# A change to a kernel

A Trainium2 kernel in raw Bass. Each change is traced through the code before it is run; then its result is given, and at the end why.

## The inputs

The reference program's inputs, by name, type and shape:

~~~text
L0_attn_x: float32 [16, 512, 128]
L0_attn_W_in: float32 [128, 512]
L0_attn_W_xp: float32 [256, 129]
L0_attn_W_B: float32 [64, 256]
L0_attn_W_C: float32 [64, 256]
L0_attn_W_out: float32 [256, 128]
L0_attn_D: float32 [256]
L0_attn_A_log: float32 []
L0_ffn_Wg: float32 [8, 128]
L0_ffn_ln_scale: float32 [8, 128]
L0_ffn_ln_bias: float32 [8, 128]
L0_ffn_W1: float32 [8, 128, 32]
L0_ffn_b1: float32 [8, 32]
L0_ffn_W2: float32 [8, 32, 128]
L0_ffn_b2: float32 [8, 128]
L1_attn_Wq: float32 [1024, 128]
L1_attn_Wk: float32 [1024, 128]
L1_attn_Wv: float32 [128, 128]
L1_attn_Wdl: float32 [192, 128]
L1_attn_Wdt: float32 [16, 128]
L1_attn_Wout: float32 [128, 128]
L1_attn_A_log: float32 [16]
L1_attn_dt_bias: float32 [16]
L1_attn_Lp: float32 [16, 12]
L1_attn_ln_g: float32 [128]
L1_attn_ln_b: float32 [128]
L1_ffn_wf: float32 [128, 128]
L1_ffn_uf: float32 [128, 128]
L1_ffn_bf: float32 [128]
L1_ffn_wi: float32 [128, 128]
L1_ffn_ui: float32 [128, 128]
L1_ffn_bi: float32 [128]
L1_ffn_wc: float32 [128, 128]
L1_ffn_uc: float32 [128, 128]
L1_ffn_bc: float32 [128]
L1_ffn_wo: float32 [128, 128]
L1_ffn_uo: float32 [128, 128]
L1_ffn_bo: float32 [128]
L1_ffn_in_c: float32 [128]
~~~

## The kernel

This version passes the check below. Parts that the changes do not touch are left out, as marked.

~~~python
import numpy as np
B, T, D = 16, 512, 128
TILES = T // 128
INNER, STATE = 256, 64
E, HID = 8, 32
H, HS, HD = 16, 64, 8
LEVELS = 10
CHUNK = 32
NODES = 32
EPS = 1e-5
BIG = 1e30
def _weight_columns():
# ... lines 13 to 26 left out
def _offsets(columns):
    at, out = 0, {}
# ... lines 29 to 32 left out
def build(nc, x, weights, consts, out):
# ... lines 34 to 38 left out
    wat, wwidth = _offsets(_weight_columns())
    cat, cwidth = _offsets(_const_columns())
    with ExitStack() as ctx:
        def sb(name, cols, dt=fp32, rows=128):
            return ctx.enter_context(nc.sbuf_tensor(name, [rows, cols], dt))
# ... lines 44 to 48 left out
        W = sb("W", kept)
        K = sb("K", cwidth)
        def w(name, a=0, b=None, rows=128):
            at, width = wat[name]
# ... lines 53 to 55 left out
        def k(name, a=0, b=None, rows=128):
            at, width = cat[name]
            return K[0:rows, at + a:at + (width if b is None else b)]
        def tile(t, n, width=128):
            return t[:, n * width:(n + 1) * width]
# ... lines 61 to 66 left out
        GT = sb("GT", H * 128)
# ... lines 68 to 97 left out
        x1 = sb("x1", T)
# ... lines 99 to 105 left out
        xn1 = sb("xn1", T)
# ... lines 107 to 109 left out
        lam = sb("lam", TILES * 160)
        x1Th = sb("x1Th", T, fp32r)
        x1Tl = sb("x1Tl", T, fp32r)
        cgt = sb("cgt", 64)
# ... lines 114 to 120 stand in the diff
        lam_own = sb("lam_own", 64 * 6)
        member = sb("member", NODES)
        left_t = sb("left_t", 128)
# ... lines 124 to 126 left out
        vp = sb("vp", 2048)
        vbd = sb("vbd", TILES * 512)
        rs = sb("rs", 2048)
        ms = sb("ms", 2048)
        nodes = ms
        yt, ytT, ob = rs[:, 0:T], rs[:, T:2 * T], skip
        tf, ti, tg = ms[:, 0:T], ms[:, T:2 * T], rs[:, 3 * T:4 * T]
# ... lines 134 to 136 left out
        cell = sb("cell", T)
        hx_dram = nc.dram_tensor("hx_scratch", (B, 128, T), fp32, kind="Internal").ap()
        res_dram = nc.dram_tensor("res_scratch", (B, 128, T), fp32, kind="Internal").ap()
        res = sb("res", T)
        WQ, WK = w("Wq"), w("Wk")
        POOL_ADDS = 9
        spare = sb("spare", 2 * T)
# ... lines 144 to 152 stand in the diff
        names = """ident_loaded front_loaded products_loaded consts_loaded heads_loaded loaded folded setup_ps setup_ev bias_ready G_ps G_ready Gh_ready Gl_ready gates_xh_ready gates_xl_ready
            x_loaded st0_ready mv0_ready ln0_steps r0_ready vr_steps q0_ready rr_ready xn_ready xh_ready
            xnT_ps xhT_ps xnT_ready xhT_ready logit_ps top1_steps ohT_ready delta_ps sp0_steps delta_ready decay0_ready
# ... lines 156 to 160 left out
            lev_diff lev_neg e4_ready alpha_steps beta_ready vp_ready r_ps r_copied m_ps m_copied
            gx_ps gx_copied cgrow_ready diff_ready diff_abs decay_ready own_steps lamx_ready nodes_ready nodesT_ready
            s_ps lam_ps dlam_ready w_ready vbd_zero vbd_ready y1_ps ym_ready y2_ps lev_ps lev_ready levsum_ready
            yt_ready ytT_ps ytT_ready wo_ps ob_ready st2_ready mv2_ready ln2_ready r2_ready n_ready
            res_init skip_ready ng_ready res_ready res_stored f_ps i_ps g_ps tf_ready ti_ready tg_ready ig_ready c_ready
            cp_ps cp_ready end_loaded0 end_loaded1 end_loaded2 end_sum end_tanh end_add end_pool_add end_stored""".split()
        R = {n: sem(n) for n in names}
        def later(i, n=0):
            return not (isinstance(i, int) and i == 0 and n == 0)
        def view(ap, spec, **sizes):
            return ap.rearrange(spec, **sizes)
        def spread(ap, shape):
            return ap.broadcast_to(shape)
# ... lines 174 to 183 left out
        def _(sp):
            def first():
                load_x(0)
                heads, rest, front = wat["Wq"][0], cat["sel6"][0], wat["Wvdw"][0]
                sp.dma_start(K[:, 0:rest], consts[:, 0:rest]).then_inc(R["ident_loaded"], 16)
                sp.dma_start(W[:, 0:front], weights[:, 0:front]).then_inc(R["front_loaded"], 16)
                sp.dma_start(gx[:, 0:heads - kept], weights[:, kept:heads]).then_inc(R["products_loaded"], 16)
                sp.dma_start(K[:, rest:cwidth], consts[:, rest:cwidth]).then_inc(R["consts_loaded"], 16)
                sp.dma_start(gx[:, heads - kept:wwidth - kept], weights[:, heads:wwidth]).then_inc(R["heads_loaded"], 16)
                sp.dma_start(W[:, front:kept], weights[:, front:kept]).then_inc(R["loaded"], 16)
            def load_x(j):
                if later(j):
                    sp.wait_ge(R["x1_ready"], j)
# ... lines 197 to 201 left out
            def store_hx(i):
                sp.wait_ge(R["vdw_ready"], 4 * i + 4)
                sp.dma_start(view(row(hx_dram, i), "p (k d) -> p k d", d=D),
                             view(vdw[:, :], "p (k c) -> p k c", k=TILES)[:, :, 304:432]).then_inc(R["hx_stored"], 16)
            def store_res(i):
                sp.wait_ge(R["res_ready"], i + 1)
                sp.dma_start(row(res_dram, i), res[:, :]).then_inc(R["res_stored"], 16)
            def load(group, hx, rs):
                for b in range(*hx):
                    sp.dma_start(end_hx[b], row(hx_dram, b)).then_inc(R[f"end_loaded{group}"], 16)
                for b in range(*rs):
                    sp.dma_start(end_res[b], row(res_dram, b)).then_inc(R[f"end_loaded{group}"], 16)
# ... lines 214 to 219 left out
            def store(b, end_view, src):
                sp.dma_start(view(out[b], "(k p) d -> p k d", p=128)[:, end_view], view(src, "p (k d) -> p k d", d=D)[:, end_view])\
                    .then_inc(R["end_stored"], 16)
            def last():
                sp.wait_ge(R["res_stored"], 16 * (B - 2))
                sp.wait_ge(R["hx_stored"], 16 * (B - 1))
# ... lines 226 to 236 stand in the diff
                    store(b, whole, end_hx[b])
                for b in range(POOL_ADDS, B - 1):
                    sp.wait_ge(R["end_add"], b + 1 - POOL_ADDS)
                    store(b, whole, end_hx[b])
                for half in range(2):
                    sp.wait_ge(R["end_add"], B - POOL_ADDS + 1 + half)
                    store(B - 1, slice(2 * half, 2 * half + 2), end_hx[B - 1])
                sp.wait_ge(R["end_stored"], 16 * (B + 1))
            schedule(sp, first, stages, last)
        @block.tensor
        def _(pe):
            def delta_weights():
                pe.wait_ge(R["front_loaded"], 16)
                pe.wait_ge(R["products_loaded"], 16)
                for q in range(2):
                    mm = pe.matmul(P1[1][:, 0:128], w("WinT", 128 * q, 128 * q + 128),
                                   spread(w("wdelta", q, q + 1), [128, 128]), start=(q == 0), stop=(q == 1))
# ... lines 254 to 274 left out
            def fold_heads(order, m):
                bank = (0, 1, 3, 4)[order % 4]
# ... lines 277 to 285 left out
                for a in range(4):
                    h = 4 * g + a
                    rows, cols = slice(HS * (h // 8), HS * (h // 8) + HS), slice(D * (h % 8), D * (h % 8) + D)
# ... lines 289 to 339 left out
            def logits(j):
# ... lines 341 to 345 left out
                pe.matmul(P0[2][0:32, :], w("WgT"), xnT[:, :], start=True, stop=True).then_inc(R["logit_ps"], 1)
            def deltas(j):
                pe.matmul(P0[0][:, :], Mdelta[:, :], xnT[:, :], start=True, stop=True).then_inc(R["delta_ps"], 1)
            def project(j, bank, free, value, lhs, done):
                pe.wait_ge(R[free], value)
                pe.matmul(P0[bank][:, :], lhs, xnT[:, :], start=True, stop=True).then_inc(R[done], 1)
# ... lines 352 to 398 left out
            def values(j):
                pe.wait_ge(R["x1T_ready"], j + 1)
                for n, free in enumerate(("dlam_ready", "ym_ready", "yt_ready", "x1Th_ready")):
                    if n == 0 and not later(j):
                        pe.wait_ge(R["G_ready"], 8)
                    if n == 3:
                        pe.wait_ge(R[free], j + 1)
                    elif later(j):
                        pe.wait_ge(R[free], 4 * j)
                    pe.matmul(P1[(2 + n) % 5][:, 0:VDW], tile(x1T, n), w("Wvdw"), start=True, stop=True)\
                        .then_inc(R["vdw_ps"], 1)
            def heads(i, a, b):
                for h in range(a, b):
                    if h < 4:
                        pe.wait_ge(R["vdw_ready"], 4 * i + h + 1)
                    else:
                        pe.wait_ge(R["gx_copied"], 16 * i + h - 2)
                    if h == 0:
                        pe.wait_ge(R["x1Tl_ready"], i + 1)
                    if not later(i) and h % 8 == 0:
                        pe.wait_ge(R["Gl_ready"], h // 8 + 1)
                    pe.matmul(head_bank(h)[:, :], tile(Gl, h), x1Th[:, :], start=True, stop=False)
                    pe.matmul(head_bank(h)[:, :], tile(Gh, h), x1Tl[:, :], start=False, stop=False)
                    pe.matmul(head_bank(h)[:, :], tile(Gh, h), x1Th[:, :], start=False, stop=True).then_inc(R["gx_ps"], 1)
            def running_sums(i):
# ... lines 424 to 426 left out
                for n in range(1, TILES):
                    mm = pe.matmul(P1[2][:, H * n:64], spread(ones[:, 0:1], [128, 128]), g[:, 0:64 - H * n],
                                   start=False, stop=(n == TILES - 1))
                mm.then_inc(R["cgT_ps"], 1)
            def left_ends(i):
# ... lines 432 to 434 left out
                pe.matmul(P1[2][:, 192:224], k("sel_last"),
                          view(cgt[:, :], "p (a b h) -> p a b h", a=2, b=2)[:, :, 0, :], start=True, stop=True)
                pe.matmul(P1[2][:, 224:240], k("sel_last"), cgt[:, 16:32], start=True, stop=True)\
# ... lines 438 to 456 stand in the diff
                    pe.wait_ge(R["G_ready"], 8)
                for g in range(4):
                    if g == 3:
                        pe.wait_ge(R["m_copied"], 4 * i + 1)
                    bank = P1[(4, 0, 3, 4)[g]]
                    for a in range(4):
                        h = 4 * g + a
                        mm = pe.matmul(bank[:, 120 * a:120 * a + 120], tile(GT, h),
                                       view(rs[:, 0:1920], "p (n c) -> p n c", c=128)[:, :, HD * h:HD * h + HD],
                                       start=True, stop=True)
                    mm.then_inc(R["m_ps"], 1)
            def pair_scores(i, n):
                if n == 0:
                    if later(i):
                        pe.wait_ge(R["ob_ready"], i)
                    pe.wait_ge(R["gx_copied"], 16 * i + 16)
                else:
                    pe.wait_ge(R["w_ready"], 4 * i + n)
                for c in range(4):
                    mm = pe.matmul(P1[1][32 * c:32 * c + 32, :], x1T[:, 128 * n + 32 * c:128 * n + 32 * c + 32],
                                   view(gx[:, :], "p (h t) -> p h t", h=H)[:, :, 128 * n + 32 * c:128 * n + 32 * c + 32],
                                   start=True, stop=True)
                mm.then_inc(R["s_ps"], 1)
# ... lines 480 to 486 left out
            def levels(i, n):
                pe.wait_ge(R["m_copied"], 4 * i + 4)
                if n > 0:
                    pe.wait_ge(R["lev_ready"], 4 * i + n)
                node = lambda a: tile(ms, a)
# ... lines 492 to 499 stand in the diff
            def chunk_values(i, n):
                if n > 0:
# ... lines 502 to 505 left out
                for g in range(4):
                    at = 512 * n + 128 * g
                    mm = pe.matmul(tile(P1[3], g), pair[:, at:at + 128], vbd[:, at:at + 128], start=True, stop=True)
# ... lines 509 to 529 left out
            def recurrence(i, j, n):
                if n == 0:
                    pe.wait_ge(*((R["c_ready"], i) if later(i) else (R["gates_xl_ready"], 1)))
                    if j is None:
                        pe.wait_ge(R["x1Tl_ready"], i + 1)
                free, done = ("g0_ready", "g1_ready", "x1_ready")[n], ("f_ps", "i_ps", "g_ps")[n]
                pe.wait_ge(R[free], B if j is None else j + 1)
                pe.matmul(P0[n][:, :], tile(gates_xl, n), x1Th[:, :], start=True, stop=False)
                pe.matmul(P0[n][:, :], tile(gates_xh, n), x1Tl[:, :], start=False, stop=False)
                pe.matmul(P0[n][:, :], tile(gates_xh, n), x1Th[:, :], start=False, stop=False)
                pe.matmul(P0[n][:, :], w("gates_c", 128 * n, 128 * n + 128), cell[:, :],
                          start=False, stop=True).then_inc(R[done], 1)
            def stages(i, j):
                if i is not None:
# ... lines 544 to 553 stand in the diff
                    logits(j)
                    deltas(j)
                if i is not None:
                    left_ends(i)
                    heads(i, 8, 12)
                if j is not None:
                    scan_x(j)
                if i is not None:
                    heads(i, 12, 14)
                if j is not None:
                    scan_b(j)
                if i is not None:
                    heads(i, 14, H)
# ... lines 567 to 607 left out
                if i is not None:
                    chunk_values(i, 3)
                    if j is not None:
                        recurrence(i, j, 0)
                        recurrence(i, j, 1)
                if j is not None:
                    turn_x1(j)
                if i is not None:
                    chunk_sums(i, 3)
                    if j is not None:
                        recurrence(i, j, 2)
# ... lines 619 to 623 left out
            def cell_out():
                pe.wait_ge(R["c_ready"], B)
                pe.wait_ge(R["tf_ready"], B)
                for n in range(TILES):
                    mm = pe.matmul(tile(P0[0], n), tile(cell, n), w("uo"), start=True, stop=True)
# ... lines 629 to 641 stand in the diff
                left_halves(i)
                pair_levels(i, 0)
                node_matrices(i)
# ... lines 645 to 658 left out
        def _(act):
# ... lines 660 to 665 left out
            def scan_weights():
                for n, dst in enumerate((MB, MC)):
                    act.wait_ge(R["setup_ps"], 4 + n)
                    act.activation(dst[:, :], P1[2 - n][:, 0:256], ACT.Copy).then_inc(R["setup_ev"], 1)
# ... lines 670 to 673 left out
            def heads_high_part():
                act.wait_ge(R["G_ready"], 4)
                for half in range(2):
                    act.activation(tile(Gh, half, 1024), tile(pair, half, 1024), ACT.Copy).then_inc(R["Gh_ready"], 1)
            def first():
# ... lines 679 to 686 left out
                act.activation(Mdelta[:, :], P1[1][:, 0:128], ACT.Copy).then_inc(R["setup_ev"], 1)
# ... lines 688 to 708 left out
                act.activation(gates_xh[:, :], w("gates_x"), ACT.Copy).then_inc(R["gates_xh_ready"], 1)
# ... lines 710 to 730 left out
            def turned_n(j):
# ... lines 732 to 734 left out
                act.activation(xnT[:, :], P0[0][:, :], ACT.Copy).then_inc(R["xnT_ready"], 1)
            def turned_h(j):
# ... lines 737 to 739 left out
                act.activation(xhT[:, :], P0[1][:, :], ACT.Copy).then_inc(R["xhT_ready"], 1)
            def delta(j):
# ... lines 742 to 744 left out
                act.activation(sp0[:, :], P0[0][:, :], ACT.Abs).then_inc(R["sp0_steps"], 1)
# ... lines 746 to 749 left out
            def decay(j):
                act.wait_ge(R["delta_ready"], j + 1)
                act.activation(decay0[:, :], decay0[:, :], ACT.Exp, scale=neg_a0[:, 0:1]).then_inc(R["decay0_ready"], 1)
            def xi_copy(j):
                if later(j):
                    act.wait_ge(R["yd1_ready"], j)
                for q, bank in ((0, 1), (1, 2)):
                    act.wait_ge(R[f"xi{q}_ps"], j + 1)
                    act.activation(tile(xi, q, T), P0[bank][:, :], ACT.Copy).then_inc(R[f"xi{q}_ready"], 1)
            def gate_tanh(j, q):
# ... lines 760 to 762 left out
                act.activation(tile(th, q, T), P0[1 + q][:, :], ACT.Tanh, scale=0.5).then_inc(R[f"th{q}_ready"], 1)
# ... lines 764 to 777 left out
            def turned1(i):
# ... lines 779 to 781 left out
                act.activation(x1T[:, :], P1[0][:, :], ACT.Copy).then_inc(R["x1T_ready"], 1)
            def high_part(i):
# ... lines 784 to 786 left out
                act.activation(x1Th[:, :], P1[0][:, :], ACT.Copy).then_inc(R["x1Th_ready"], 1)
            def values(i):
                if later(i):
                    act.wait_ge(R["vbd_ready"], i)
                if later(i):
                    act.wait_ge(R["vp_ready"], i)
# ... lines 793 to 798 left out
            def heads(i, a, b):
                for h in range(a, b):
                    if h == 0:
                        if later(i):
                            act.wait_ge(R["s_ps"], 4 * i)
                    act.wait_ge(R["gx_ps"], 16 * i + h + 1)
                    act.activation(tile(gx, h, T), head_bank(h)[:, :], ACT.Copy).then_inc(R["gx_copied"], 1)
# ... lines 806 to 812 left out
            def lam_logs(i):
                if later(i):
                    act.wait_ge(R["nodes_ready"], i)
                if later(i):
                    act.wait_ge(R["alpha_steps"], 2 * i)
                act.wait_ge(R["vdw_ready"], 4 * i + 4)
                act.activation(view(lam[:, :], "p (k c) -> p k c", k=TILES),
# ... lines 820 to 822 left out
                act.activation(lam[:, :], lam[:, :], ACT.Exp, scale=-1.0).then_inc(R["lam_steps"], 1)
                act.wait_ge(R["lam_steps"], 3 * i + 2)
                act.activation(lam[:, :], lam[:, :], ACT.Ln, bias=1.0).then_inc(R["lam_steps"], 1)
            def own_values(i):
# ... lines 827 to 830 left out
                for c in range(4):
                    p = slice(32 * c, 32 * c + 32)
                    cp = act.activation(view(vbd[p, :], "p (n g c v) -> p n g c v", n=TILES, g=4, c=4)[:, :, :, c],
                                        view(view(vdw[p, :], "p (n c) -> p n c", n=TILES)[:, :, 0:128],
                                             "p n (g v) -> p n g v", g=4), ACT.Copy)
# ... lines 836 to 841 stand in the diff
                    act.wait_ge(R["diff_ready"], 4 * i + n + 1)
                    act.activation(tile(pair, n, 512), tile(pair, n, 512), ACT.Abs).then_inc(R["diff_abs"], 1)
            def pair_decay(i):
# ... lines 845 to 847 left out
            def left_halves(i, a, b):
                if a == 0 and later(i):
                    act.wait_ge(R["m_ps"], 4 * i)
                    act.wait_ge(R["ob_ready"], i)
                    act.wait_ge(R["c_ready"], B if isinstance(i, int) else i)
# ... lines 853 to 859 stand in the diff
                for g in range(4):
                    act.wait_ge(R["m_ps"], 4 * i + g + 1)
                    src = view(P1[(4, 0, 3, 4)[g]][:, 0:480], "p (a n e) -> p a n e", a=4, e=HD)
                    dst = view(ms[:, 0:1920], "p (n g a e) -> p g a n e", g=4, a=4, e=HD)[:, g]
                    for a in range(4):
                        cp = act.activation(dst[:, a], src[:, a], ACT.Copy)
                    cp.then_inc(R["m_copied"], 1)
            def project_out(i):
                act.wait_ge(R["ytT_ps"], i + 1)
                act.activation(ytT[:, :], P1[1][:, :], ACT.Copy).then_inc(R["ytT_ready"], 1)
            def recurrence(i, n):
                ps, done = (("f_ps", "tf_ready"), ("i_ps", "ti_ready"), ("g_ps", "tg_ready"))[n]
                act.wait_ge(R[ps], i + 1)
                act.activation((tf, ti, tg)[n][:, :], P0[n][:, :], ACT.Tanh, bias=w("gate_b", n, n + 1),
# ... lines 874 to 880 stand in the diff
                if i is not None and j is not None:
                    rstd0(j)
                if i is not None:
                    heads(i, 0, 2)
                    gate_logs(i)
# ... lines 886 to 894 stand in the diff
                if j is not None:
                    delta(j)
                if i is not None:
                    heads(i, 8, 10)
                    level_decay(i)
                    heads(i, 10, 12)
                if j is not None:
# ... lines 902 to 913 stand in the diff
                    left_halves(i, 2, TILES)
                    own_values(i)
                    node_matrices(i)
# ... lines 917 to 923 left out
                if j is not None:
                    rstd(j, mv1[:, :], sm1, "mv1_ready", "ln1_ready", "r1_ready")
                    if i is not None:
                        gelus()
                        recurrence(i, 0)
                        recurrence(i, 1)
                    turned1(j)
                    high_part(j)
                    if i is not None:
                        recurrence(i, 2)
# ... lines 934 to 936 left out
            def last():
                i = B - 1
                values(i)
# ... lines 940 to 954 stand in the diff
                pair_decay(i)
                left_halves(i, 2, TILES)
                own_values(i)
                node_matrices(i)
                for b in range(B):
                    end_tanh(b)
# ... lines 961 to 965 left out
        def _(dve):
            steps = [0]
            def step(ins):
                steps[0] += 1
# ... lines 970 to 975 stand in the diff
                w1 = view(w("W1"), "p (e h) -> p e h", e=E)
                step(dve.tensor_tensor(w1, w1, spread(w("lns").unsqueeze(2), [128, E, HID]), ALU.mult))
                step(dve.tensor_scalar(w("Wout0"), w("Wout0"), 0.5, None, ALU.mult))
            def expert_sums():
                b2 = w("b2", rows=32)
                part, rest = th[0:32, 0:128], th[0:32, 128:256]
                step(dve.memset(th[0:32, 256:384], 0.0))
                for n in range(3):
                    step(dve.tensor_copy(b2_b[:, :], b2 if n == 0 else rest))
                    step(dve.tensor_copy(part, b2_b[:, :]))
                    if n < 2:
                        step(dve.tensor_tensor(rest, b2 if n == 0 else rest, part, ALU.subtract))
                    step(dve.scalar_tensor_tensor(th[0:32, 256:384], part, k("b2_part", n, n + 1, 32), th[0:32, 256:384],
                                                  ALU.mult, ALU.add))
                step(dve.tensor_copy(b2_b[:, :], th[0:32, 256:384]))
            def later_weights():
                step(dve.tensor_tensor_scan(upto[:, :], spread(ones[:, 0:1], [128, 128]), ident, 0.0, ALU.mult, ALU.add))
# ... lines 993 to 995 left out
                step(dve.tensor_scalar(w("gates_c"), w("gates_c"), 0.5, None, ALU.mult))
                step(dve.tensor_scalar(w("gate_b", 0, 2), w("gate_b", 0, 2), 0.5, None, ALU.mult))
                step(dve.tensor_scalar(cell[:, :], spread(w("c0"), [128, T]), 2.0, None, ALU.mult))
            def node_vectors():
# ... lines 1000 to 1002 left out
                at = 0
                for level in range(5, 0, -1):
                    count = CHUNK >> level
# ... lines 1006 to 1022 left out
            def heads_low_part(half):
                dve.wait_ge(R["Gh_ready"], half + 1)
# ... lines 1025 to 1082 left out
            def turn_logits(j):
                dve.wait_ge(R["logit_ps"], j + 1)
                dve.transpose(lgT[:, :], P0[2][0:32, :]).then_inc(R["top1_steps"], 1)
            def top1(j):
# ... lines 1087 to 1093 left out
                dve.tensor_tensor(eq, lg, spread(mx.unsqueeze(2), [32, 16, E]), ALU.is_ge).then_inc(R["top1_steps"], 1)
# ... lines 1095 to 1137 left out
            def gate0(j, q):
# ... lines 1139 to 1142 left out
                dve.scalar_tensor_tensor(tile(y, q, T), tile(xi, q, T), w("Dskip", q, q + 1), tile(y, q, T),
                                         ALU.mult, ALU.add).then_inc(R[f"yd{q}_ready"], 1)
# ... lines 1145 to 1148 left out
            def sum0(j):
# ... lines 1150 to 1152 left out
                dve.tensor_tensor(x1[:, :], P0[2][:, :], xin[:, :], ALU.add).then_inc(R["x1_ready"], 1)
            def norm1(i):
# ... lines 1155 to 1157 left out
                if later(i):
                    dve.wait_ge(R["skip_ready"], i)
                    dve.wait_ge(R["r_ps"], 4 * i)
                normalise(xn1, x1, mv1, sm1[:, 4:8]).then_inc(R["xn1_ready"], 1)
# ... lines 1162 to 1164 left out
            def gate_inputs(i):
                c = lambda n: dts[:, 64 * n:64 * n + 64]
                heads = lambda ap: view(ap, "p (k h) -> p k h", k=TILES)
# ... lines 1168 to 1170 left out
                dve.tensor_tensor(heads(c(0)), view(vdw[:, :], "p (k c) -> p k c", k=TILES)[:, :, 288:304],
                                  spread(w("dtb").unsqueeze(1), [128, TILES, H]), ALU.add).then_inc(R["dt_in"], 1)
            def gates1(i):
                c = lambda n: dts[:, 64 * n:64 * n + 64]
                heads = lambda ap: view(ap, "p (k h) -> p k h", k=TILES)
                dve.wait_ge(R["dt_act"], 3 * i + 2)
                dve.tensor_scalar(c(4), c(2), 1.0, 1.0, ALU.add, ALU.subtract).then_inc(R["dt_steps"], 1)
                dve.wait_ge(R["dt_act"], 3 * i + 3)
                dve.wait_ge(R["dt_steps"], 6 * i + 1)
                dve.scalar_tensor_tensor(c(5), c(4), 0.0, c(4), ALU.is_equal, ALU.add).then_inc(R["dt_steps"], 1)
# ... lines 1181 to 1188 left out
                dve.scalar_tensor_tensor(c(8), c(0), 0.0, c(7), ALU.max, ALU.add).then_inc(R["dt_steps"], 1)
# ... lines 1190 to 1192 left out
            def lam_sum(i):
                dve.wait_ge(R["lam_steps"], 3 * i + 3)
                l = view(lam[:, :], "p (k c) -> p k c", k=TILES)
                dve.scalar_tensor_tensor(l, view(vdw[:, :], "p (k c) -> p k c", k=TILES)[:, :, 128:288], 0.0, l,
                                         ALU.max, ALU.add).then_inc(R["lam_ready"], 1)
            def fold_own(i):
                dve.wait_ge(R["lam_ready"], i + 1)
                if later(i):
                    dve.wait_ge(R["nodes_ready"], i)
                l = view(lam[:, :], "p (m l) -> p m l", l=LEVELS)
                own = view(lam_own[:, :], "p (m l) -> p m l", l=6)
                dve.tensor_tensor(own, spread(l[:, :, 0:1], [128, 64, 6]),
                                  spread(own_coef[:, :].unsqueeze(1), [128, 64, 6]), ALU.mult).then_inc(R["own_steps"], 1)
                dve.tensor_tensor(l[:, :, 1:6], l[:, :, 1:6],
                                  spread(rbit[:, :].unsqueeze(1), [128, 64, 5]), ALU.mult).then_inc(R["own_steps"], 1)
                dve.wait_ge(R["own_steps"], 2 * i + 2)
                dve.tensor_tensor(l[:, :, 1:6], l[:, :, 1:6], own[:, :, 0:5], ALU.add).then_inc(R["lamx_ready"], 1)
            def node_lams(i):
# ... lines 1211 to 1216 left out
                at = 0
                for level in range(5, 0, -1):
                    count = CHUNK >> level
# ... lines 1220 to 1222 left out
                dve.tensor_copy(nd[:, :, at:at + 1], own[:, :, 5:6]).then_inc(R["nodes_ready"], 1)
            def node_rows(i):
                dve.wait_ge(R["nodes_ready"], i + 1)
# ... lines 1226 to 1233 left out
            def level_factors(i):
                dve.wait_ge(R["cgc_ps"], i + 1)
                P = P1[2]
                dve.tensor_tensor(view(lev[:, 0:128], "p (a m) -> p a m", a=2), view(P[:, 64:192], "p (a m) -> p a m", a=2),
                                  spread(cgt[:, :].unsqueeze(1), [128, 2, 64]), ALU.subtract)
                dve.tensor_tensor(view(lev[:, 128:192], "p (a b h) -> p a b h", a=2, b=2),
                                  spread(view(P[:, 192:224], "p (a h) -> p a h", a=2).unsqueeze(2), [128, 2, 2, H]),
                                  view(cgt[:, :], "p (a b h) -> p a b h", a=2, b=2), ALU.subtract)
                dve.tensor_tensor(view(lev[:, 192:256], "p (a h) -> p a h", a=TILES),
                                  spread(P[:, 224:240].unsqueeze(1), [128, TILES, H]),
# ... lines 1244 to 1247 left out
            def level_weights(i):
                dve.wait_ge(R["lam_ready"], i + 1)
                for n in range(TILES):
                    last = dve.tensor_tensor(view(alpha[:, :], "p (l k h) -> p l k h", l=4, k=TILES)[:, :, n],
                                             view(lam[:, :], "p (k h l) -> p k l h", k=TILES, l=LEVELS)[:, n, 6:10],
                                             spread(view(k("alpha_mask"), "p (l k) -> p l k", l=4)[:, :, n:n + 1], [128, 4, H]),
                                             ALU.mult)
                last.then_inc(R["alpha_steps"], 1)
# ... lines 1256 to 1270 stand in the diff
                    dve.wait_ge(R["y1_ps"], 4 * i)
                dve.transpose(view(pair[:, :], "p (m t) -> p m t", t=CHUNK), spread(cgt[:, :].unsqueeze(2), [128, 64, CHUNK]))\
                    .then_inc(R["cgrow_ready"], 1)
            def pair_weights(i, n):
                dve.wait_ge(R["decay_ready"], 4 * i + n + 1)
                dve.wait_ge(R["lam_ps"], 4 * i + n + 1)
                dve.tensor_tensor(tile(pair, n, 512), tile(pair, n, 512), P1[2][:, :], ALU.mult)\
                    .then_inc(R["dlam_ready"], 1)
                dve.wait_ge(R["s_ps"], 4 * i + n + 1)
                dve.wait_ge(R["dlam_ready"], 4 * i + n + 1)
                dve.tensor_tensor(tile(pair, n, 512), tile(pair, n, 512), P1[1][:, :], ALU.mult)\
                    .then_inc(R["w_ready"], 1)
            def level_sum(i, n):
                dve.wait_ge(R["lev_ps"], 4 * i + n + 1)
                al = view(alpha[:, :], "p (l k h) -> p k l h", l=4, k=TILES)[:, n]
                runs = [[(0, 0, 2)], [(0, 0, 3)], [(0, 0, 2), (2, 3, 1)], [(0, 0, 4)]][n]
                for at, level, count in runs:
                    o = view(lv[:, 128 * at:128 * (at + count)], "p (l h e) -> p l h e", l=count, e=HD)
# ... lines 1289 to 1293 left out
                count = sum(r[2] for r in runs)
# ... lines 1295 to 1304 left out
            def tile_sum(i, n):
# ... lines 1306 to 1310 left out
                dve.tensor_tensor(tile(yt, n), lvs[:, :], P1[4][:, 0:128], ALU.add).then_inc(R["yt_ready"], 1)
            def attention_out(i):
                dve.wait_ge(R["wo_ps"], i + 1)
                dve.wait_ge(R["skip_ready"], i + 1)
                dve.tensor_tensor(ob[:, :], P1[1][:, :], skip[:, :], ALU.add).then_inc(R["ob_ready"], 1)
# ... lines 1316 to 1321 left out
            def recurrence(i):
                dve.wait_ge(R["tf_ready"], i + 1)
                if later(i):
                    dve.wait_ge(R["c_ready"], i)
                dve.scalar_tensor_tensor(tf[:, :], tf[:, :], 1.0, cell[:, :], ALU.add, ALU.mult)
                dve.wait_ge(R["tg_ready"], i + 1)
                dve.wait_ge(R["ti_ready"], i + 1)
                dve.scalar_tensor_tensor(ti[:, :], ti[:, :], 1.0, tg[:, :], ALU.add, ALU.mult).then_inc(R["ig_ready"], 1)
                dve.wait_ge(R["ig_ready"], i + 1)
                dve.wait_ge(R["g_ps"], i + 1)
                dve.scalar_tensor_tensor(cell[:, :], tf[:, :], 0.5, ti[:, :], ALU.mult, ALU.add).then_inc(R["c_ready"], 1)
            def cell_out():
                dve.wait_ge(R["cp_ps"], 1)
                dve.tensor_tensor(view(c_out[:, :], "p (k d) -> p k d", d=D), view(P0[0][:, :], "p (k d) -> p k d", d=D),
# ... lines 1336 to 1348 stand in the diff
                if i is not None:
                    gate_inputs(i)
                if j is not None:
# ... lines 1352 to 1412 left out
            def last_attention_out():
                dve.wait_ge(R["wo_ps"], B)
                dve.wait_ge(R["res_ready"], B - 1)
                dve.tensor_tensor(ob[:, :], P1[1][:, :], xn1[:, :], ALU.add).then_inc(R["ob_ready"], 1)
            def last_norm():
# ... lines 1418 to 1424 left out
                dve.wait_ge(R["end_add"], B - POOL_ADDS)
                for n in range(TILES):
                    done = dve.scalar_tensor_tensor(tile(end_hx[B - 1], n), tile(skip, n), sm2[:, 4 + n:5 + n],
                                                    tile(end_hx[B - 1], n), ALU.mult, ALU.add)
                    if n % 2 == 1:
                        done.then_inc(R["end_add"], 1)
            def last():
# ... lines 1432 to 1442 left out
                recurrence(i)
# ... lines 1444 to 1447 left out
                pair_weights(i, 0)
                own_heads(i, 0)
                pair_weights(i, 1)
                level_sum(i, 0)
                tile_sum(i, 0)
                own_heads(i, 1)
                pair_weights(i, 2)
                level_sum(i, 1)
# ... lines 1456 to 1470 stand in the diff
                last_norm()
            schedule(dve, first, stages, last)
        @block.gpsimd
        def _(pool):
            def residual(j):
# ... lines 1476 to 1478 left out
                pool.tensor_tensor(view(res[:, :], "p (k d) -> p k d", d=D), view(x1[:, :], "p (k d) -> p k d", d=D),
                                   spread(w("lnbias").unsqueeze(1), [128, TILES, D]), ALU.add).then_inc(R["res_init"], 1)
            def pair_differences(i):
                pool.wait_ge(R["loaded"], 16)
                pool.wait_ge(R["cgrow_ready"], i + 1)
                for n in range(TILES):
                    pw = view(tile(pair, n, 512), "p (m t) -> p m t", t=CHUNK)
                    pool.tensor_tensor(pw, pw, spread(cgt[:, H * n:H * n + H].unsqueeze(2), [128, H, CHUNK]), ALU.subtract)\
                        .then_inc(R["diff_ready"], 1)
            def level_values(i):
                if later(i):
# ... lines 1490 to 1502 stand in the diff
            def keep_skip(i):
                pool.wait_ge(R["loaded"], 16)
                if later(i):
                    pool.wait_ge(R["ob_ready"], i)
                pool.tensor_copy(skip[:, :], xn1[:, :]).then_inc(R["skip_ready"], 1)
            def finish(i):
                pool.wait_ge(R["n_ready"], i + 1)
                pool.tensor_tensor(view(skip[:, :], "p (k d) -> p k d", d=D), view(skip[:, :], "p (k d) -> p k d", d=D),
                                   spread(w("lng").unsqueeze(1), [128, TILES, D]), ALU.mult).then_inc(R["ng_ready"], 1)
                pool.wait_ge(R["ng_ready"], i + 1)
                pool.tensor_tensor(res[:, :], res[:, :], skip[:, :], ALU.add).then_inc(R["res_ready"], 1)
            def last_residual():
                pool.wait_ge(R["x1_ready"], B)
                pool.wait_ge(R["xn1_ready"], B)
                pool.tensor_tensor(view(x1[:, :], "p (k d) -> p k d", d=D), view(x1[:, :], "p (k d) -> p k d", d=D),
                                   spread(w("lnbias").unsqueeze(1), [128, TILES, D]), ALU.add).then_inc(R["res_init"], 1)
            def end_sum(b):
                rows = lambda ap: view(ap, "p (k d) -> p k d", d=D)
                hx = view(vdw[:, :], "p (k c) -> p k c", k=TILES)[:, :, 304:432] if b == B - 1 else rows(end_hx[b])
                pool.tensor_tensor(rows(end_hx[b]), hx, rows(c_out[:, :]), ALU.add).then_inc(R["end_sum"], 1)
            def end_add(b):
                pool.wait_ge(R["end_tanh"], b + 1)
                pool.tensor_tensor(end_hx[b], end_hx[b], end_res[b], ALU.add).then_inc(R["end_pool_add"], 1)
            def last():
# ... lines 1527 to 1531 left out
                pool.wait_ge(R["nodes_ready"], B)
                pool.wait_ge(R["cp_ready"], 1)
# ... lines 1534 to 1540 stand in the diff
                    end_add(b)
            def stages(i, j):
                pair_differences(i)
# ... lines 1544 to 1553 left out
def _pack(columns, parts):
    at, width = _offsets(columns)
# ... lines 1556 to 1559 left out
def _consts():
# ... lines 1561 to 1566 left out
    at = 0
    for level in range(5, 0, -1):
# ... lines 1569 to 1581 left out
    beta = np.zeros((128, TILES, 5), np.float32)
# ... lines 1583 to 1603 left out
def kernel(**inputs):
# ... lines 1605 to 1610 left out
    heads = lambda v: _np.concatenate([_columns_of(v[:H * HS // 2], HS), _columns_of(v[H * HS // 2:], HS)], 0)
# ... lines 1612 to 1644 left out
~~~

## The check

Each version is built for the chip and then run in the instruction-level simulator with its race detector on. The run must end, and the outputs must be finite and agree with the reference within bounds. A version can fail by a data race, a semaphore race, a deadlock, NaN or inf, wrong values, a read of memory that it has not written, or a refusal by the build. The simulator fills memory that was never written with NaN and refuses most reads of bytes that still belong to an earlier tile.

## Change 1, to the kernel above

~~~diff
--- before.py
+++ after.py
@@ -114,7 +114,6 @@
         lev = sb("lev", 256)
         e4 = sb("e4", 256)
         alpha = sb("alpha", 256)
-        beta = sb("beta", TILES * 5 * H)
         gx = sb("gx", H * T)
         pair = sb("pair", TILES * 512)
         nodesT = sb("nodesT", TILES * 512)
@@ -144,9 +143,9 @@
         free = [tile(t, n, T) for t in (y, gelu, xi, th) for n in range(2)] \
             + [t[:, :] for t in (xnT, xhT, xn, xh, xin, decay0, MBC)] \
             + [w("Win"), W[:, wat["Wout0"][0]:wat["b2"][0]], tile(spare, 0, T), tile(spare, 1, T)]
-        end_hx = free[0:9] + [tile(GT, n, T) for n in range(4)] + [tile(vp, n, T) for n in range(2)] + [free[18]]
-        end_res = free[9:18] + [tile(vp, n, T) for n in range(2, 4)] + [tile(gx, n, T) for n in range(3)] \
-            + [res[:, :], x1[:, :]]
+        end_hx = free[0:9] + [tile(vp, n, T) for n in range(4)] \
+            + [cell[:, :], W[:, wat["gates_c"][0]:wat["gates_c"][0] + T], free[18]]
+        end_res = free[9:18] + [tile(GT, n, T) for n in range(4)] + [lam[:, 0:T], res[:, :], x1[:, :]]
         c_out = sp0
         P0 = [psum(f"p0_{n}") for n in range(3)]
         P1 = [psum(f"p1_{n}") for n in range(5)]
@@ -226,11 +225,14 @@
                 sp.wait_ge(R["x1_ready"], B)
                 sp.wait_ge(R["u1_ps"], B)
                 load(0, (0, 9), (0, 9))
+                sp.wait_ge(R["cp_ps"], 1)
+                load(1, (13, 15), (0, 0))
+                sp.wait_ge(R["r_ps"], 4 * B)
+                load(1, (9, 13), (0, 0))
+                sp.wait_ge(R["nodes_ready"], B)
+                load(2, (0, 0), (13, 14))
                 sp.wait_ge(R["m_ps"], 4 * B)
-                sp.wait_ge(R["r_ps"], 4 * B)
-                load(1, (9, 15), (9, 11))
-                sp.wait_ge(R["s_ps"], 4 * B)
-                load(2, (0, 0), (11, 14))
+                load(2, (0, 0), (9, 13))
                 whole = slice(0, TILES)
                 for b in range(POOL_ADDS):
                     sp.wait_ge(R["end_pool_add"], b + 1)
@@ -438,19 +440,24 @@
                     .then_inc(R["cgc_ps"], 1)
             def left_halves(i):
                 pe.wait_ge(R["vp_ready"], i + 1)
-                for n in range(TILES):
-                    if n < 3:
-                        pe.wait_ge(R["gx_copied"], 16 * i + 14 + n)
-                    else:
-                        pe.wait_ge(R["r_copied"], 4 * i + 1)
-                    bank = P1[(3, 4, 0, 3)[n]]
-                    if n == 1:
-                        pe.matmul(bank[:, 384:512], tile(xn1, 0), vp[:, 512:640], start=True, stop=False)
-                        pe.matmul(bank[:, 384:512], tile(xn1, 1), vp[:, 1024:1152], start=False, stop=True)
-                    at = (0, 640, 1152, 1664)[n]
-                    cols = 512 if n in (0, 2) else 384
-                    pe.matmul(bank[:, 0:cols], tile(xn1, n), vp[:, at:at + cols], start=True, stop=True)\
-                        .then_inc(R["r_ps"], 1)
+                low, high, at = slice(0, 64), slice(64, 128), (0, 512, 896, 1280)
+                pe.wait_ge(R["gx_copied"], 16 * i + 15)
+                for n in range(TILES):
+                    if n == 2:
+                        pe.wait_ge(R["gx_copied"], 16 * i + 16)
+                    low_mm = pe.matmul(P1[(3, 0)[n // 2]][:, 256 * (n % 2):256 * (n % 2) + 256], tile(xn1, n)[low, :],
+                                       vp[low, at[n]:at[n] + 256], start=True, stop=True)
+                    high_mm = pe.matmul(tile(P1[4], n), tile(xn1, n)[high, :], vp[high, at[n]:at[n] + 128],
+                                        start=True, stop=True)
+                    if n % 2 == 1:
+                        low_mm.then_inc(R["r_ps"], 1)
+                high_mm.then_inc(R["r_ps"], 1)
+                pe.wait_ge(R["r_copied"], 4 * i + 1)
+                for a, n in enumerate((0, 2)):
+                    pe.matmul(tile(P1[3], a), tile(xn1, n), vp[:, at[n] + 256:at[n] + 384], start=True, stop=True)
+                pe.matmul(tile(P1[3], 2), tile(xn1, 0), vp[:, 384:512], start=True, stop=False)
+                pe.matmul(tile(P1[3], 2), tile(xn1, 1), vp[:, at[1] + 256:at[1] + 384], start=False, stop=True)\
+                    .then_inc(R["r_ps"], 1)
             def node_matrices(i):
                 pe.wait_ge(R["r_copied"], 4 * i + 4)
                 if not later(i):
@@ -492,8 +499,8 @@
                 bank = P1[0]
                 for c in range(2):
                     pe.matmul(bank[64 * c:64 * c + 64, 0:128], x1T[:, 128 * n + 64 * c:128 * n + 64 * c + 64],
-                              node(4 * n + c), start=True, stop=True)
-                full = [4 * n + 2] + [[], [3], [7], [11, 7]][n]
+                              node((2 * n, 8 + n)[c]), start=True, stop=True)
+                full = [2 * n + 1] + [[], [12], [14], [13, 14]][n]
                 for a, m in enumerate(full):
                     mm = pe.matmul(bank[:, 128 * (a + 1):128 * (a + 2)], tile(x1T, n), node(m), start=True, stop=True)
                 mm.then_inc(R["lev_ps"], 1)
@@ -544,10 +551,12 @@
                     heads(i, 0, 4)
                 if j is not None:
                     turn_xn(j)
+                if i is not None:
+                    heads(i, 4, 5)
+                if j is not None:
                     turn_xh(j)
                 if i is not None:
-                    heads(i, 4, 6)
-                    heads(i, 6, 7)
+                    heads(i, 5, 7)
                     running_sums(i)
                     heads(i, 7, 8)
                 if j is not None:
@@ -629,13 +638,14 @@
                 mm.then_inc(R["cp_ps"], 1)
             def last():
                 i = B - 1
-                for n in range(3):
-                    recurrence(i, None, n)
-                heads(i, 0, 7)
+                heads(i, 0, 4)
+                recurrence(i, None, 0)
+                pe.wait_ge(R["gx_copied"], H * i + 1)
                 running_sums(i)
-                heads(i, 7, 8)
+                recurrence(i, None, 1)
                 left_ends(i)
-                heads(i, 8, 13)
+                recurrence(i, None, 2)
+                heads(i, 4, 13)
                 cell_out()
                 heads(i, 13, H)
                 pair_scores(i, 0)
@@ -836,6 +846,8 @@
                 cp.then_inc(R["vbd_ready"], 1)
             def level_decay(i):
                 act.wait_ge(R["lev_neg"], i + 1)
+                if later(i):
+                    act.wait_ge(R["vp_ready"], i)
                 act.activation(e4[:, :], lev[:, :], ACT.Exp).then_inc(R["e4_ready"], 1)
             def pair_distance(i):
                 for n in range(TILES):
@@ -853,7 +865,7 @@
                 for n in range(a, b):
                     cols = 384 if n == 3 else 512
                     act.wait_ge(R["r_ps"], 4 * i + n + 1)
-                    act.activation(rs[:, 512 * n:512 * n + cols], P1[(3, 4, 0, 3)[n]][:, 0:cols], ACT.Copy)\
+                    act.activation(rs[:, 512 * n:512 * n + cols], P1[(3, 0, 4, 3)[n]][:, 0:cols], ACT.Copy)\
                         .then_inc(R["r_copied"], 1)
             def node_matrices(i):
                 act.wait_ge(R["nodesT_ready"], i + 1)
@@ -874,7 +886,9 @@
                                scale=(0.5, 0.5, 1.0)[n]).then_inc(R[done], 1)
             def end_tanh(b):
                 act.wait_ge(R["end_sum"], b + 1)
-                act.activation(end_hx[b], end_hx[b], ACT.Tanh).then_inc(R["end_tanh"], 1)
+                if b >= POOL_ADDS + 3:
+                    act.wait_ge(R["end_add"], b - 2 - POOL_ADDS)
+                act.activation(end_hx[b] if b < POOL_ADDS else P0[b % 3][:, :], end_hx[b], ACT.Tanh).then_inc(R["end_tanh"], 1)
             def stages(i, j):
                 if i is not None:
                     values(i)
@@ -886,9 +900,12 @@
                     heads(i, 2, 4)
                 if j is not None:
                     turned_n(j)
+                if i is not None:
+                    heads(i, 4, 5)
+                if j is not None:
                     turned_h(j)
                 if i is not None:
-                    heads(i, 4, 6)
+                    heads(i, 5, 6)
                     lam_logs(i)
                 if i is not None:
                     heads(i, 6, 8)
@@ -902,12 +919,12 @@
                     xi_copy(j)
                 if i is not None:
                     heads(i, 12, 14)
+                if j is not None:
+                    decay(j)
+                if i is not None:
+                    heads(i, 14, H)
                     if later(i):
                         rstd2(i - 1)
-                if j is not None:
-                    decay(j)
-                if i is not None:
-                    heads(i, 14, H)
                     pair_distance(i)
                     left_halves(i, 0, 2)
                     pair_decay(i)
@@ -940,15 +957,15 @@
                 gate_logs(i)
                 lam_logs(i)
                 rstd2(i - 1)
-                heads(i, 0, 3)
+                heads(i, 0, 4)
                 exps()
                 recurrence(i, 0)
-                heads(i, 3, 6)
                 recurrence(i, 1)
+                heads(i, 4, 6)
+                recurrence(i, 2)
                 heads(i, 6, 8)
-                recurrence(i, 2)
+                level_decay(i)
                 heads(i, 8, 11)
-                level_decay(i)
                 heads(i, 11, H)
                 pair_distance(i)
                 left_halves(i, 0, 2)
@@ -970,6 +987,8 @@
                 ins.then_inc(R["folded"], 1)
                 dve.wait_ge(R["folded"], steps[0])
             def expert_weights():
+                half = k("beta_mask", 0, 1)
+                step(dve.tensor_tensor(half, half, k("beta_mask", 1, 2), ALU.add))
                 step(dve.tensor_copy(expert_b[:, :], k("expert", rows=32)))
                 dve.wait_ge(R["setup_ps"], 2)
                 dve.tensor_tensor(bias_u[:, :], P1[0][:, 0:2], w("b1"), ALU.add).then_inc(R["bias_ready"], 1)
@@ -1256,15 +1275,8 @@
                 dve.wait_ge(R["e4_ready"], i + 1)
                 dve.wait_ge(R["alpha_steps"], 2 * i + 1)
                 dve.tensor_tensor(alpha[:, :], alpha[:, :], e4[:, :], ALU.mult).then_inc(R["alpha_steps"], 1)
-                bt = view(beta[:, :], "p (k s h) -> p k s h", k=TILES, s=5)
-                bm = view(k("beta_mask"), "p (k s) -> p k s", k=TILES)
-                e = view(e4[:, :], "p (l k h) -> p k l h", l=4, k=TILES)
-                if later(i):
-                    dve.wait_ge(R["vp_ready"], i)
-                dve.tensor_tensor(bt[:, :, 0:2], spread(e[:, :, 0:1], [128, TILES, 2, H]),
-                                  spread(bm[:, :, 0:2].unsqueeze(3), [128, TILES, 2, H]), ALU.mult)
-                dve.tensor_tensor(bt[:, :, 2:5], e[:, :, 1:4],
-                                  spread(bm[:, :, 2:5].unsqueeze(3), [128, TILES, 3, H]), ALU.mult).then_inc(R["beta_ready"], 1)
+                dve.wait_ge(R["alpha_steps"], 2 * i + 2)
+                dve.tensor_scalar(e4[:, 0:64], e4[:, 0:64], k("beta_mask", 0, 1), None, ALU.mult).then_inc(R["beta_ready"], 1)
             def token_rows(i):
                 dve.wait_ge(R["cgt_ready"], i + 1)
                 if later(i):
@@ -1336,13 +1348,13 @@
                                   spread(w("bo").unsqueeze(1), [128, TILES, D]), ALU.add).then_inc(R["cp_ready"], 1)
             def end_add(b):
                 dve.wait_ge(R["end_tanh"], b + 1)
-                if b == 11:
-                    dve.wait_ge(R["end_loaded2"], 16 * 3)
+                if b == POOL_ADDS:
+                    dve.wait_ge(R["end_loaded2"], 16 * 5)
                 if b == B - 2:
                     dve.wait_ge(R["res_ready"], B - 1)
                 if b == B - 1:
                     dve.wait_ge(R["res_init"], B)
-                dve.tensor_tensor(end_hx[b], end_hx[b], end_res[b], ALU.add).then_inc(R["end_add"], 1)
+                dve.tensor_tensor(end_hx[b], P0[b % 3][:, :], end_res[b], ALU.add).then_inc(R["end_add"], 1)
             def stages(i, j):
                 if j is not None:
                     norm0(j)
@@ -1456,15 +1468,17 @@
                 tile_sum(i, 1)
                 end_add(POOL_ADDS)
                 own_heads(i, 2)
+                pair_weights(i, 3)
                 level_sum(i, 2)
-                pair_weights(i, 3)
                 tile_sum(i, 2)
                 end_add(POOL_ADDS + 1)
                 level_sum(i, 3)
+                end_add(POOL_ADDS + 2)
+                end_add(POOL_ADDS + 3)
                 own_heads(i, 3)
-                end_add(POOL_ADDS + 2)
+                end_add(POOL_ADDS + 4)
                 tile_sum(i, 3)
-                for b in range(POOL_ADDS + 3, B):
+                for b in range(POOL_ADDS + 5, B):
                     end_add(b)
                 last_attention_out()
                 stats2(i)
@@ -1490,13 +1504,13 @@
                     pool.wait_ge(R["r_ps"], 4 * i)
                 pool.wait_ge(R["beta_ready"], i + 1)
                 at = 0
-                for n, runs in enumerate((((0, 5),), ((0, 3), (4, 1)), ((0, 4),), ((0, 3),))):
+                for n, runs in enumerate((((0, 4),), ((0, 2), (3, 1)), ((0, 3),), ((0, 2),))):
                     v = view(vdw[:, VDW * n:VDW * n + 128], "p (h e) -> p h e", e=HD)
-                    bt = view(beta[:, 80 * n:80 * n + 80], "p (s h) -> p s h", h=H)
-                    for slot, count in runs:
+                    e = view(e4[:, :], "p (l k h) -> p k l h", l=4, k=TILES)[:, n]
+                    for level, count in runs:
                         last = pool.tensor_tensor(view(vp[:, at:at + 128 * count], "p (s h e) -> p s h e", s=count, e=HD),
                                                   spread(v.unsqueeze(1), [128, count, H, HD]),
-                                                  spread(bt[:, slot:slot + count].unsqueeze(3), [128, count, H, HD]),
+                                                  spread(e[:, level:level + count].unsqueeze(3), [128, count, H, HD]),
                                                   ALU.mult)
                         at += 128 * count
                 last.then_inc(R["vp_ready"], 1)
@@ -1534,7 +1548,7 @@
                 pool.wait_ge(R["end_loaded0"], 16 * 18)
                 for b in range(9):
                     end_sum(b)
-                pool.wait_ge(R["end_loaded1"], 16 * 8)
+                pool.wait_ge(R["end_loaded1"], 16 * 6)
                 for b in range(9, B):
                     end_sum(b)
                 for b in range(POOL_ADDS):
~~~

### Trace

1. The hunks, in order.
 - `beta` buffer removed.
 - `end_hx`/`end_res` remapped onto `vp`, `cell`, `W` from `gates_c`, `GT` and `lam`.
 - The sync loads are regrouped, with new waits on `cp_ps`, `r_ps`, `nodes_ready` and `m_ps`.
 - PE `left_halves` becomes 64-row matmuls on P1[3], P1[0], P1[4]; `levels` gets new node indices.
 - PE/ACT `heads` split at 4/5; the PE tail is reordered.
 - ACT `level_decay` waits on `vp_ready`; `left_halves` uses banks (3,0,4,3).
 - `end_tanh` writes P0[b%3]; ACT `decay` and the tail are reordered.
 - DVE sums two `beta_mask` columns, masks `e4` in place, and reads P0 in `end_add`; its tail is reordered.
 - Pool `level_values` reads `e4` and packs 12 blocks; the `end_loaded1` count changes.

2. Layout of `vp`. Runs are 4, 3, 3, 2 blocks of 128, so tiles start at 0, 512, 896, 1280, the same as `at`. The total of 1536 fits in 2048. Tile 1 takes levels 0,1,3: its third block, at 768, is level 3. Tile 0 has level 2 at 256 and level 3 at 384. Tile 2 has level 2 at 1152. The final three outputs are tile 0 level 2, tile 2 level 2, and tile 0 level 3 plus tile 1 level 3 (384 and `at[1]+256` = 768). These match the old pairings.

3. Node numbers. `rs[0:512]` from P1[3] holds low-half levels 0,1 of tiles 0,1 (nodes 0..3). P1[0] gives nodes 4..7, P1[4] gives the high-half level 0 of tiles 0..3 (8..11), and P1[3] again gives 12,13,14. `levels` reads 2n, 8+n, 2n+1 and [], [12], [14], [13,14]. For n=3 this is levels 0,1,2,3, which fits run (0,0,4); for n=2 it is levels 0,1,3, which fits its runs. The index trace closes.

4. Does the single mask replace five? Row slices 0..63 and 64..127 now do the half selection. Column 0 plus column 1 of `beta_mask` keeps both old slot masks, and the rows pick the right one. The old slot for level 1 used its own mask; its new product is taken only over the low rows. The mask values are in left-out lines, but node placement by query half (c=0 reads 2n, c=1 reads 8+n) agrees. `e4[:, 0:64]` is level 0 for all tiles under "(l k h)".

5. Is `e4` overwritten too early? DVE waits `alpha_steps` 2i+2 after alpha read it. Pool waits `beta_ready`. ACT rewrites it only after `vp_ready` i. At i=1 that is 1, at i=15 it is 15. Every reader is covered.

6. PSUM in `left_halves`. By the head waits (h-2 copied) and the old waits of 14, 15, 16, heads 13, 14, 15 lie in P1[3], P1[4], P1[0]. The new wait of 15 covers banks 3 and 4; 16 comes before n=2 touches bank 0. Do row tiles collide? Low goes to banks 3/0 and high to bank 4, never one bank. The full-row matmuls onto P1[3] wait `r_copied` 4i+1, the copy of P1[3]. `r_ps` rises at n=1 low, n=3 low, n=3 high and the last: 4 per trip. MATMULs complete in program order (Trainium skill, "TensorE: Matmul & The Clock Gate"), so the first count covers n=0 too. The one open accumulation pair has no other start inside it. The row slices start at 0 and 64, which are legal.

7. Endings, hx. List lengths: 9+4+3=16 and 9+4+3=16. `cell` loads after `cp_ps`, which follows every gate matmul and `cell_out`. The W slice is 512 wide, while `gates_c` is used for 384 columns; the next 128 columns are named in left-out lines. The last read of `uo` is also under `cp_ps`. `vp` loads after `r_ps` 64, its last read.

8. Endings, res. `GT` loads after `m_ps` 64. `lam` (640 columns) loads after `nodes_ready` 16; is the alpha reader done? `r_ps` 64 was waited first, and it needs `vp_ready`, hence `beta_ready`, hence `alpha_steps`. Closed. Counts: group 1 is 2+4=6, group 2 is 1+4=5, both equal to the waits.

9. P0 ring. b=9,10,11 use banks 0,1,2. Pool's `cp_ready` wait orders the DVE read of P0[0] before them, and through `c_ready` and `cp_ps` also ACT's own last reads of banks 1,2. b=12 waits `end_add` 1 (b=9 read), b=15 waits 4 (b=12). DVE adds 9..12 before `own_heads(i, 3)`, needing no ACT work beyond the tanh chain. Totals: 7 adds plus 2 in `last_norm` = 9, the final store wait. ACT/DVE on one bank are always ordered, so `PSUM_COLLISION` does not arise.

10. PE tail: head 0 is in P1[2] (values use (2+n)%5), and `running_sums` writes P1[2]; the added `wait_ge(R["gx_copied"], H * i + 1)` covers it. `recurrence(2)` now follows `left_ends`. Could DVE run its `recurrence(i)` before producing `cgt_ready`? That would cycle. Eleven DVE lines precede it and are left out, so the cycle is not shown. ACT `level_decay` follows `recurrence(2)`, which PE can then reach without head 4.

11. DVE `pair_weights(i, 3)` before `level_sum(i, 2)` follows the order of the earlier trips (`pair_weights(2)` before `level_sum(1)`). It needs `s_ps` 4, which needs `w_ready` 3. The PE order is left out; no printed line makes it depend on `level_sum(2)`.

12. The stage split: PE turn_xn, head 4, turn_xh; ACT turned_n, head 4, turned_h, in step. ACT `decay` ahead of heads 14..15 needs `delta_ready` only. The DVE producer's place is left out.

13. Setup: the added `step` shifts `folded` by one. Any waits of other engines on it would be in left-out lines, as is the wait for the constants before `expert_weights`. No printed line contradicts either.

14. No printed line gives a fault. The riskiest accesses are the reuse of `lam` and of P0; they are closed by the `r_ps`/`nodes_ready` waits and by `end_add`. What remains is tail order or setup counts in unseen lines. The forecast is a pass.

Verdict before the run: it passes the check (chance of passing: 73 in 100).

### Result

The version passed the check. It also gave the right result on a Trainium2 chip.

## Why change 1 passed

A near version failed with a data race:

~~~text
PsumBankConflict: PSUM bank conflict (core 0): PE WRITE(p1_2) and the earlier Activation READ(p1_2) both use PSUM bank 5, partitions 0-31, and nothing orders them: the earlier instruction is Activation instruction #1326 and engine PE is only synchronized with Activation instructions through #1320.
Prior Instruction I-1806 : ACT Activation wait:S[gx_ps]>=241 out=[dt.float32@gx_set:[[8192, 128], [1, 512]]] in=[dt.float32@p1_2_set:[[512, 128], [1, 512]], 0, 1, 0] func=ActivationFunctionType.Copy  update:S[gx_copied]++1
[cut]
~~~

From that version to this one:

~~~diff
--- before.py
+++ after.py
@@ -641,4 +641,5 @@
                 heads(i, 0, 4)
                 recurrence(i, None, 0)
+                pe.wait_ge(R["gx_copied"], H * i + 1)
                 running_sums(i)
                 recurrence(i, None, 1)
~~~

The place nearest to breaking is the reordered PE tail. `running_sums` writes P1[2]. Head 0 of round 15 also lies there, and Activation still has to copy it out.

In the old order `heads(i, 0, 7)` came before `running_sums`. Its head 4 waits for `gx_copied` 16·15 + 2 = 242 and its head 6 for 244, both past head 0's copy, which is 241. The new order issues only `heads(i, 0, 4)` and `recurrence(i, None, 0)` before it. Heads 0 to 3 wait only for `vdw_ready` (head 0 also for `x1Tl_ready`), and neither those nor the waits of `recurrence` cover this copy.

The near version lacked one line. Its message names the pair: the copy waiting for `gx_ps` >= 241 = 16·15 + 1, which is head 0, reads p1_2, and PE then writes p1_2. PE was synchronized with Activation only through #1320, while the copy is #1326. The message as printed gives no PE id, but the one added line stands directly before `running_sums`, whose printed matmuls write P1[2], and it removes the fault.

`pe.wait_ge(R["gx_copied"], H * i + 1)` asks for 241, the count that this copy raises, so the read ends before the write. In the steady stages `heads(i, 4, 5)` and `heads(i, 5, 7)` still precede `running_sums`, and head 4's wait for 16i + 2 already protects it.

The rule is in the message: two engines on one PSUM bank and the same partitions must be ordered. The Trainium skill's PSUM page says such an overlap raises `PSUM_COLLISION`. The near version on a chip: not run.

The trace in hindsight. Step 10 decided it: it placed head 0 in P1[2] and named the added wait. One detail of step 1 is false: it calls the sync waits on `r_ps` and `m_ps` new, but both stood there before and were only moved, while the wait on `s_ps` was dropped. Nothing in the forecast rests on it.

Step 14 ranked `lam` and P0 as riskiest. The near version shows that removing the P1[2] wait does break the kernel; no run tests the other two.

Step 10's bank came by inference, as `head_bank` is left out, and the message confirms it. Its doubt about a cycle through the eleven unseen DVE lines, the PE order in step 11, the `delta_ready` producer in step 12 and the setup waits in step 13 rested on left-out lines. Step 4 guessed the mask values, and step 7 left the 128 columns after `gates_c` open. The simulator pass settles these for the simulated run, and the correct chip result is separate evidence.

To carry over. When matmul groups are moved later on PE, check whether a wait inside a moved group was also what kept a following PE write off a PSUM bank that Activation still reads; here the waits of heads 4 to 6 on `gx_copied` did that for P1[2].
